# A change to a kernel

A Trainium2 kernel in raw Bass. Each change is traced through the code before it is run; then its result is given, and at the end why.

## The inputs

From the reference program:

~~~python
kernel_name = 'mk_xattn_ffn_d2_seqx_r8_3bed34'
~~~

The reference program's inputs, by name, type and shape:

~~~text
x: float32 [8, 256, 128]
ctx_1024: float32 [8, 256, 128]
L0_xattn_w_out: float32 [128, 128]
L0_xattn_b_out: float32 [128]
L0_ffn_Wr: float32 [128, 8]
L0_ffn_W1: float32 [8, 128, 512]
L0_ffn_W2: float32 [8, 512, 128]
L1_xattn_W_Q: float32 [128, 128]
L1_xattn_b_Q: float32 [128]
L1_xattn_W_K: float32 [128, 128]
L1_xattn_b_K: float32 [128]
L1_xattn_W_V: float32 [128, 128]
L1_xattn_b_V: float32 [128]
L1_xattn_W_O: float32 [128, 128]
L1_xattn_b_O: float32 [128]
L1_ffn_w_gate: float32 [384, 128]
L1_ffn_w_up: float32 [384, 128]
L1_ffn_w_down: float32 [128, 384]
~~~

## The kernel

This version passes the check below. Parts that the changes do not touch are left out, as marked.

~~~python
from contextlib import ExitStack
import concourse.bass as bass
from concourse import mybir
ALU = mybir.AluOpType
ACT = mybir.ActivationFunctionType
AX = mybir.AxisListType
F32 = mybir.dt.float32
BF16 = mybir.dt.bfloat16
I32 = mybir.dt.int32
I16 = mybir.dt.int16
U16 = mybir.dt.uint16
P = 128
B, S, D = 8, 256, 128
H, DK = 16, 8
NT = B * S // P
TPB = S // P
PAIRS = H // 2
QUADS = H // 4
E8 = 8
HID = 512
HC = HID // P
REG = B * S + P
MT = NT + E8 - 1
FF = 384
FC = FF // P
BLK = 32
EPS = 1e-5
ACT_QMAX = 2.0 ** 15 - 1.0
W_QMAX = 2.0 ** 3 - 1.0
TINY = 1e-12
Q_SLOT = (0, 0, 0, 1, 1, 2)
K_SLOT = (0, 1, 2, 0, 1, 0)
SLOTS = len(Q_SLOT)
SROW = 2 * DK
SROWS = SLOTS * SROW
MROW = P - 2 * 3
RING = 4
ISQ = float(DK) ** -0.5
MAGIC = 1.5 * 2.0 ** 23
NB = FC * B * S // 512
def emit(nc, A, out):
    ctx = ExitStack()
    with ctx:
        def sb(name, shape, dt=F32):
            return ctx.enter_context(nc.sbuf_tensor(name, shape, dt))
        sems = {}
        def sm(name, i=""):
            key = f"{name}_{i}"
            if key not in sems:
                sems[key] = ctx.enter_context(nc.semaphore(key))
            return sems[key]
        PER_LAYER = dict(ln_step=15 * (B + 6), st_done=8 * B, exp_done=8 * B, a_done=16 * B, red_done=16 * B, pv_done=4 * B,
                         parts_ready=B, q_evac=2 * B, mt_evac=B, mt_done=B, mx_ready=B, v_ready=B, xn_ready=B,
                         xn2_ready=B, t_done=B, ot_evac=B, ont_done=B, ont_evac=B, ott_done=B, norm_done=B,
                         y_done=B, x_done=B,
                         q_loaded=16 * SLOTS * (B // RING), m_loaded=16 * (B // 2))
        def upto(name, L, n, i=""):
            return sm(name, i), n + L * PER_LAYER[name]
        T, V, G, C = nc.tensor, nc.vector, nc.gpsimd, nc.scalar
        ident = sb("ident", [P, P])
        identb = sb("identb", [P, P], BF16)
        ones = sb("ones", [P, P])
        before = sb("before", [P, P])
        x = sb("x", [P, NT, D])
        xn = sb("xn", [P, NT, D])
        ctxt = sb("ctxt", [P, NT, D])
        v1 = sb("v1", [P, NT, D])
        kstack = sb("kstack", [P, RING, 2, PAIRS, S], BF16)
        qstack = sb("qstack", [P, RING, PAIRS, S], BF16)
        qparts = sb("qparts", [P, 2, 3, S], BF16)
        qf = sb("qf", [P, 2, S])
        qr = sb("qr", [P, S])
        xnt = sb("xnt", [P, S])
        ex = sb("ex", [P, 4, 2, TPB, S])
        vpad = sb("vpad", [P, 2, TPB, H, 32])
        mx = sb("mx", [P, 2, TPB, 2, PAIRS])
        mr = sb("mr", [P, TPB, 2, PAIRS])
        mparts = sb("mparts", [P, TPB, 2, 3, PAIRS], BF16)
        mt = sb("mt", [2 * 3 * PAIRS, 2, S], BF16)
        ot = sb("ot", [P, 2, S])
        rec = sb("rec", [P, TPB, H])
        on = sb("on", [P, TPB, D])
        ont = sb("ont", [P, S])
        xsb = ot[:, :, :].rearrange("p a (b d) -> p (a b) d", b=2)
        xst = ont[:, :].rearrange("p (a t) -> p a t", a=2)
        ysb = on
        wo = [sb("wo0", [P, D]), sb("wo1", [P, D])]
        bo = [sb("bo0", [P, D]), sb("bo1", [P, D])]
        wq = sb("wq", [P, D])
        wk = sb("wk", [P, D])
        wv = sb("wv", [P, D])
        bv = sb("bv", [P, D])
        bqk = sb("bqk", [P, 2])
        stat = sb("stat", [P, 2, 4, 6])
        mv = sb("mv", [P, 2, 4, 2])
        nw = sb("nw", [P, 2, 4, 4])
        nmr = sb("nmr", [P, 2, 4])
        w12 = sb("w12", [P, E8 * 2 * HID])
        c28 = sb("c28", [P, 7168])
        ctx_t = c28[:, 0:2048]
        kr = c28[:, 2048:4096]
        kp = c28[:, 4096:7168].bitcast(BF16).rearrange("p (c t) -> p c t", c=3)
        t2 = sb("t2", [P, S])
        wr = sb("wr", [P, E8])
        epri = sb("epri", [P, E8])
        tidx = sb("tidx", [P, MT])
        lg = sb("lg", [P, NT, E8])
        v8 = sb("v8", [P, NT, E8])
        oh = sb("oh", [P, NT, E8])
        run = sb("run", [P, NT + 1, E8])
        tmp = sb("tmp", [P, NT, E8])
        m1 = sb("m1", [P, NT])
        posf = sb("posf", [P, NT])
        ebase = sb("ebase", [P, NT])
        gate = sb("gate", [P, NT])
        ntile = sb("ntile", [P, E8])
        ntile_i = sb("ntile_i", [P, E8], I16)
        cnt = sb("cnt", [P, E8])
        cnt_i = sb("cnt_i", [P, E8], I32)
        incl = sb("incl", [P, E8])
        excl = sb("excl", [P, E8])
        slot = sb("slot", [P, NT], I32)
        gslot = sb("gslot", [P, NT], I32)
        cmp_ = sb("cmp_", [P, MT, E8])
        texpf = sb("texpf", [P, MT])
        toff = sb("toff", [P, MT])
        texp = sb("texp", [P, MT], I32)
        tbase = sb("tbase", [P, MT], I32)
        zt = sb("zt", [P, D])
        hg = sb("hg", [P, 2, HID])
        w3 = sb("w3", [P, 3 * FF])
        w3t = sb("w3t", [P, 3 * FF])
        w3i = sb("w3i", [P, 3 * FF], I16)
        wam = sb("wam", [P, 3 * FF // BLK])
        wrs = sb("wrs", [P, 3 * FF // BLK])
        sc = sb("sc", [P, 64])
        am = sb("am", [P, 5, NB])
        ex_flat = ex[:, :, :, :, :].rearrange("p a b c d -> p (a b c d)")
        neg = ex_flat[0:3 * RING, 0:PAIRS * S // 2].bitcast(BF16)
        kst_f = kstack[:, :, :, :, :].rearrange("p a b c d -> p (a b c d)").bitcast(F32)
        qst_f = qstack[:, :, :, :].rearrange("p a b c -> p (a b c)").bitcast(F32)
        kd = [nc.dram_tensor(f"kd{i}", (SROWS, PAIRS, B * S), BF16, kind="Internal").ap() for i in range(2)]
        xs_d = nc.dram_tensor("xs_d", (E8 * REG + P, D), F32, kind="Internal").ap()
        ys_d = nc.dram_tensor("ys_d", (MT * P, D), F32, kind="Internal").ap()
        ps = [ctx.enter_context(nc.psum_tensor(f"ps{i}", [P, 512], F32)) for i in range(8)]
        st_bank = [[ps[0], ps[1]], [ps[2], ps[3]]]
        a_bank = [ps[4], ps[5]]
        o_bank, misc = ps[6], ps[7]
        x_v = A["x"].rearrange("b (t p) d -> p (b t) d", p=P)
        c_v = A["ctx_1024"].rearrange("b (t p) d -> p (b t) d", p=P)
        chains = {}
        def link(eng, ins, name):
            chains[name] = chains.get(name, 0) + 1
            ins.then_inc(sm(name), 1)
            eng.wait_ge(sm(name), chains[name])
        def perm(ap):
            return ap.rearrange("a (p r d) -> a d r p", r=2, d=DK)
        def as_perm(ap):
            return ap.rearrange("a (d r p) -> a d r p", r=2, d=DK)
        def flat(ap):
            return ap.rearrange("p a b -> p (a b)")
        def keys0_pe(pe):
            pe.wait_ge(sm("ident"), 1)
            keys0_chunks_pe(pe, (0, 1))
        def keys0_chunks_pe(pe, chunks):
            for c in chunks:
                pe.wait_ge(sm("cperm"), 4 * c + 4)
                for t in range(4):
                    last = T.transpose(ps[c][:, P * t:P * t + P], xn[:, 4 * c + t, :], ident[:, :])
                last.then_inc(sm("p_k", 0), 1)
        def keys1_pe(pe):
            pe.wait_ge(*upto("exp_done", 0, 8 * B))
            for c in range(4):
                for t in range(4):
                    last = T.transpose(ps[c][:, P * t:P * t + P], ctxt[:, 4 * c + t, :], ident[:, :])
                last.then_inc(sm("p_ct"), 1)
            pe.wait_ge(sm("ld_w"), 16 * 12)
            for c in range(4):
                pe.wait_ge(sm("a_ct"), c + 1)
                T.matmul(ps[c][:, :], wk[:, :], ctx_t[:, 512 * c:512 * c + 512], start=True, stop=True).then_inc(sm("p_k", 1), 1)
        def keys1_act(act):
            for c in range(4):
                act.wait_ge(sm("p_ct"), c + 1)
                C.copy(ctx_t[:, 512 * c:512 * c + 512], ps[c][:, :]).then_inc(sm("a_ct"), 1)
            act.wait_ge(sm("ld_w"), 16 * 12)
            act.wait_ge(sm("kd_stored", 0), 16 * SLOTS)
            for c in range(4):
                act.wait_ge(sm("p_k", 1), c + 1)
                for dst in (kr[:, 512 * c:512 * c + 512], kp[:, 0, 512 * c:512 * c + 512]):
                    C.activation(dst, ps[c][:, :], ACT.Identity, bias=bqk[:, 1:2]).then_inc(sm("a_k", 1), 1)
        def keys0_dve(dve, c):
            L, col = 0, slice(512 * c, 512 * c + 512)
            dve.wait_ge(sm("a_k", L), c + 1)
            link(dve, V.tensor_tensor(kr[:, col], ps[c][:, :], kp[:, 0, col], ALU.subtract), "dve_chain")
            link(dve, V.tensor_copy(kp[:, 1, col], kr[:, col]), "dve_chain")
            V.tensor_tensor(kp[:, 2, col], kr[:, col], kp[:, 1, col], ALU.subtract).then_inc(sm("d_k", L), 1)
        def keys_sp(sp, L):
            for i in range(SLOTS):
                keys_slot_sp(sp, L, i, slice(2 * S if L == 0 else 0, B * S), "kd_stored")
        def keys_slot_sp(sp, L, i, tokens, done):
            chunks = tokens.stop // 512 if tokens.stop > 512 else 1
            sp.wait_ge(sm("a_k", L), chunks * (1 + L))
            sp.wait_ge(sm("d_k", L), chunks)
            sp.dma_start(kd[L][SROW * i:SROW * i + SROW, :, tokens].rearrange("q p t -> (q p) t"), kp[:, K_SLOT[i], tokens]).then_inc(sm(done, L), 16)
        def values1_pe(pe, c):
            pe.wait_ge(sm("a_k", 1), 2 * c + 2)
            for t in range(4):
                k = P * (4 * c + t)
                last = T.matmul(ps[c][:, P * t:P * t + P], ctx_t[:, k:k + P], wv[:, :], start=(t == 0), stop=(t == 3), skip_group_check=True)
            last.then_inc(sm("p_v1"), 1)
        def values1_dve(dve, c):
            dve.wait_ge(sm("p_v1"), c + 1)
            V.tensor_tensor(v1[:, 4 * c:4 * c + 4, :], ps[c][:, :].rearrange("p (t d) -> p t d", t=4),
                            bv[:, :].unsqueeze(1).to_broadcast([P, 4, D]), ALU.add).then_inc(sm("d_v1"), 1)
        def prologue_sp(sp):
            for i in range(4):
                sp.dma_start(ctxt[:, 4 * i:4 * i + 4, :], c_v[:, 4 * i:4 * i + 4, :]).then_inc(sm("ld_ctx", i), 16)
            sp.wait_ge(sm("neg"), 1)
            sp.wait_ge(sm("kzero"), 4)
            for r in range(2):
                k = MROW + 3 * r
                sp.dma_start(kstack[k:k + 3, :, r, :, :].rearrange("k a p t -> k a (p t)"), neg).then_inc(sm("neg_stored"), 16)
            sp.wait_ge(sm("qzero"), 2)
            for n in range(2):
                for i in range(SLOTS):
                    keys_slot_sp(sp, 0, i, slice(S * n, S * n + S), ("kd_first", "kd_second")[n])
        def first_keys_sp(sp):
            sp.wait_ge(sm("kd_first", 0), 16 * SLOTS)
            for r in range(2):
                sp.dma_start(kstack[r:SROWS:2, 0, r, :, :], kd[0][r:SROWS:2, :, 0:S]).then_inc(sm("k_first"), 16)
        def prologue_act(act):
            act.dma_start(x[:, 0:4, :], x_v[:, 0:4, :]).then_inc(sm("ld_x", 0), 16)
            act.dma_start(x[:, 4:16, :], x_v[:, 4:16, :]).then_inc(sm("ld_x", 1), 16)
            with nc.allow_non_contiguous_dma(reason="two vectors of 128 elements"):
                for i, n in enumerate(("b_q", "b_k")):
                    act.dma_start(bqk[:, i:i + 1], A[n].unsqueeze(1)).then_inc(sm("ld_w"), 16)
            for dst, n in ((wq, "w_q"), (wk, "w_k"), (wv, "L1_xattn_W_V"), (wo[0], "w_out_t"), (wo[1], "L1_xattn_W_O"), (wr, "L0_ffn_Wr")):
                act.dma_start(dst[:, :], A[n]).then_inc(sm("ld_w"), 16)
            for dst, n in ((bo[0], "L0_xattn_b_out"), (bo[1], "L1_xattn_b_O"), (bv, "L1_xattn_b_V")):
                act.dma_start(dst[:, :], A[n].partition_broadcast(P)).then_inc(sm("ld_w"), 16)
            act.dma_start(w3[:, 2 * FF:3 * FF], A["L1_ffn_w_down"]).then_inc(sm("ld_w"), 16)
            keys0_chunks_act(act, (0, 1))
        def keys0_chunks_act(act, chunks):
            for c in chunks:
                act.wait_ge(sm("p_k", 0), c + 1)
                C.copy(kp[:, 0, 512 * c:512 * c + 512], ps[c][:, :]).then_inc(sm("a_k", 0), 1)
        def prologue_pool(pool):
            G.memset(ident[:, :], 0.0).then_inc(sm("pool_chain"), 1)
            chains["pool_chain"] = 1
            pool.wait_ge(sm("pool_chain"), 1)
            G.affine_select(out=ident[:, :], in_=ident[:, :], compare_op=ALU.not_equal, fill=1.0, base=0,
                            pattern=[[-1, P]], channel_multiplier=1).then_inc(sm("ident"), 1)
            for i in (2, 3):
                G.memset(kst_f[:, 2048 * i:2048 * i + 2048], 0.0).then_inc(sm("kzero"), 1)
            for i in range(2):
                G.memset(qst_f[:, 2048 * i:2048 * i + 2048], 0.0).then_inc(sm("qzero"), 1)
            G.memset(ones[:, :], 1.0).then_inc(sm("consts"), 1)
            G.memset(zt[:, :], 0.0).then_inc(sm("consts"), 1)
            G.memset(run[:, 0, :], 0.0).then_inc(sm("consts"), 1)
            G.iota(epri[:, :], [[-1, E8]], base=E8, channel_multiplier=0, allow_small_or_imprecise_dtypes=True).then_inc(sm("consts"), 1)
            G.iota(tidx[:, :], [[1, MT]], base=0, channel_multiplier=0, allow_small_or_imprecise_dtypes=True).then_inc(sm("consts"), 1)
            pool.wait_ge(sm("ident"), 1)
            G.tensor_copy(identb[:, :], ident[:, :]).then_inc(sm("consts"), 1)
            pool.wait_ge(sm("consts"), 6)
            G.affine_select(out=before[:, :], in_=ones[:, :], compare_op=ALU.is_gt, fill=0.0, base=0, pattern=[[1, P]],
                            channel_multiplier=-1).then_inc(sm("consts"), 1)
        def prologue_pool_late(pool):
            link(pool, G.memset(vpad[:, :, :, :, :], 0.0), "pool_chain")
            for q in range(QUADS):
                o = 9 * (q % 3) + DK
                last = G.memset(vpad[:, :, :, 4 * q:4 * q + 4, o:o + 1], 1.0)
            link(pool, last, "pool_chain")
        def prologue_dve(dve):
            V.memset(neg, -1.0).then_inc(sm("neg"), 1)
            for i in (0, 1):
                V.memset(kst_f[:, 2048 * i:2048 * i + 2048], 0.0).then_inc(sm("kzero"), 1)
            cperm_dve(dve, range(8))
        def cperm_dve(dve, tiles):
            for t in tiles:
                if t % 4 == 0:
                    dve.wait_ge(sm("ld_ctx", t // 4), 16)
                V.tensor_copy(as_perm(xn[:, t, :]), perm(ctxt[:, t, :])).then_inc(sm("cperm"), 1)
        first_b, last_b = -5, B + 5
        steps = [(b, s) for b in range(first_b, last_b) for s in range(8)]
        LNB = -4
        def ok(b):
            return 0 <= b < B
        def transposed_at(b, s):
            return b + 3 if s == (3 if b < 0 else 6) and ok(b + 3) else None
        def queries_at(b, s):
            return b + 3 if s == (3 if b < 0 else 7) and ok(b + 3) else None
        def parts_at(b, s):
            n = b + 3 if b < 0 else b + 2
            return n if s == (1 if b < -1 else 4 if b < 0 else 0) and ok(n) and (b < 0 or n >= 3) else None
        def scores_at(b, s):
            g = 8 * b + s + 12
            return g // 8, g % 8
        def ln_cols(b):
            return (0 if ok(b + 4) else 2), (4 if ok(b - 2) else 2)
        def attention_sp(sp, L):
            for b, s in steps:
                if L == 0 and (b, s) == (-3, 0):
                    first_keys_sp(sp)
                n = b + 3 if b < 0 else b + 2
                if s == 0 and ok(n) and (b < 0 or n >= 3) and (L == 1 or b >= -2):
                    if n >= RING:
# ... lines 307 to 309 left out
                    if L == 1 or n > 0:
                        sp.wait_ge(sm("kd_second" if L == 0 and n == 1 else "kd_stored", L), 16 * SLOTS)
                        for r in range(2):
                            sp.dma_start(kstack[r:SROWS:2, n % RING, r, :, :], kd[L][r:SROWS:2, :, S * n:S * n + S]).then_inc(sm(f"k_loaded{L}", n % RING), 16)
                n = parts_at(b, s) if b != -1 else 2 if s == 7 else None
                if n is not None:
                    sp.wait_ge(*upto("parts_ready", L, n + 1))
# ... lines 317 to 332 left out
        def attention_pool(pool, L):
            vsrc = ctxt if L == 0 else v1
            def pl(ins):
                link(pool, ins, "pool_chain")
            for b, s in steps:
                if s == 2 and ok(b + 3):
# ... lines 339 to 343 left out
                    for i in range(2):
                        t = 2 * n + i
                        dst = xn[:, t, :]
                        last = G.tensor_scalar(as_perm(dst) if L == 0 else dst, perm(x[:, t, :]) if L == 0 else x[:, t, :],
                                               nw[:, k, 1, i:i + 1], nmr[:, k, i:i + 1], ALU.mult, ALU.add)
                    pl(last)
                    if L == 0 and n == 0:
                        pool.wait_ge(sm("ld_w"), 16 * 12)
                    G.tensor_tensor(x[:, 2 * n:2 * n + 2, :], x[:, 2 * n:2 * n + 2, :],
                                    bo[L][:, :].unsqueeze(1).to_broadcast([P, 2, D]), ALU.add).then_inc(sm("xn_ready"), 1)
                if L == 0 and (b, s) == (-2, 6):
                    prologue_pool_late(pool)
                if s == 3 and ok(b + 1):
# ... lines 357 to 359 left out
                    elif L == 0:
                        pool.wait_ge(sm("ld_ctx", 0), 16)
                    else:
                        pool.wait_ge(*upto("pv_done", 0, 4 * B))
                        pool.wait_ge(sm("d_v1"), 4)
# ... lines 365 to 391 left out
                if L == 0 and s == 5 and ok(b - 3):
                    n = b - 3
                    pool.wait_ge(sm("oh_done"), n + 1)
                    pl(G.tensor_tensor(run[:, 2 * n + 1, :], run[:, 2 * n, :], oh[:, 2 * n, :], ALU.add))
                    G.tensor_tensor(run[:, 2 * n + 2, :], run[:, 2 * n + 1, :], oh[:, 2 * n + 1, :], ALU.add).then_inc(sm("run_done"), 1)
                    pool.wait_ge(sm("run_done"), n + 1)
                if L == 1 and s == 6 and b < B - 6:
                    for t in range(0 if b == first_b else 2 * b + 12, 2 * b + 14):
                        G.indirect_dma_start(out=ctxt[:, t, :], out_offset=None, in_=ys_d,
                                             in_offset=bass.IndirectOffsetOnAxis(ap=gslot[:, t:t + 1], axis=0)).then_inc(sm("gathered", t // 2), 16)
                if s == 7 and ok(b - 2):
                    n = b - 2
# ... lines 404 to 419 left out
        def attention_act(act, L):
            for b, s in steps:
# ... lines 422 to 430 left out
                if n is not None:
                    act.wait_ge(*upto("t_done", L, n + 1))
                    if L == 0:
                        if n >= 2:
                            act.wait_ge(*upto("parts_ready", L, n - 1))
                            act.wait_ge(*upto("q_loaded", L, 96 * ((n - 2) // RING + 1), (n - 2) % RING))
                        C.copy(qf[:, n % 2, :], misc[:, 0:S]).then_inc(sm("q_evac"), 1)
                        C.copy(qparts[:, n % 2, 0, :], misc[:, 0:S]).then_inc(sm("q_evac"), 1)
                    else:
                        C.copy(xnt[:, :], misc[:, 0:S]).then_inc(sm("xnt_evac"), 1)
                n = queries_at(b, s)
                if L == 1 and n is not None:
                    act.wait_ge(sm("qp_done"), n + 1)
                    if n >= 2:
                        act.wait_ge(*upto("parts_ready", L, n - 1))
                        act.wait_ge(*upto("q_loaded", L, 96 * ((n - 2) // RING + 1), (n - 2) % RING))
                    C.activation(qf[:, n % 2, :], misc[:, 0:S], ACT.Identity, bias=bqk[:, 0:1]).then_inc(sm("q_evac"), 1)
                    C.activation(qparts[:, n % 2, 0, :], misc[:, 0:S], ACT.Identity, bias=bqk[:, 0:1]).then_inc(sm("q_evac"), 1)
                if L == 0 and (b, s) == (-3, 6):
                    keys0_chunks_act(act, (2, 3))
                if L == 0 and s == 0 and ok(b - 3):
                    act.wait_ge(sm("t2_done"), b - 2)
                    C.copy(t2[:, :], misc[:, 0:S]).then_inc(sm("t2_evac"), 1)
                if L == 0 and s == 1 and ok(b - 3):
                    n = b - 3
                    act.wait_ge(sm("lg_done"), n + 1)
                    C.copy(lg[:, 2 * n:2 * n + 2, :], misc[:, 0:2 * E8].rearrange("p (t e) -> p t e", t=2)).then_inc(sm("lg_evac"), 1)
                if s == 1 and ok(b - 1):
                    act.wait_ge(*upto("pv_done", L, 4 * b))
# ... lines 460 to 462 left out
                if s == 3 and ok(b - 1):
                    act.wait_ge(*upto("ont_done", L, b))
                    C.copy(ont[:, :], misc[:, 0:S]).then_inc(sm("ont_evac"), 1)
                if s == 5 and ok(b + 1):
                    n = b + 1
# ... lines 468 to 470 left out
                    if L == 0 and n == 0:
                        act.wait_ge(sm("neg_stored"), 16 * 2)
                    C.copy(mt[:, n % 2, :], misc[0:48, 0:S]).then_inc(sm("mt_evac"), 1)
        ln_steps = [0]
        def ln_dve(dve, L, b, u):
# ... lines 476 to 483 left out
            if u == 0:
                for i in range(c0, c1):
                    t = 2 * (b + 4) + i if i < 2 else 2 * (b - 2) + i - 2
                    if i == 0 and L == 0:
                        dve.wait_ge(sm("ld_x", 0 if b + 4 < 2 else 1), 16)
                    if i == 2:
                        dve.wait_ge(*upto("x_done", L, b - 1))
# ... lines 491 to 501 left out
            elif u == 4:
                if ok(b + 2):
                    dve.wait_ge(*upto("xn_ready", L, b + 3))
                if ok(b - 4):
                    dve.wait_ge(*upto("xn2_ready", L, b - 3))
                last = V.tensor_scalar(y.bitcast(I32), a.bitcast(I32), -1.0, float(0x5F3759DF), ALU.mult, ALU.add)
            elif u < 14:
                if u % 3 == 2:
                    last = V.tensor_tensor(a, y, y, ALU.mult)
                elif u % 3 == 0:
                    last = V.tensor_tensor(a, a, hv, ALU.mult)
                else:
                    last = V.scalar_tensor_tensor(y, a, 1.5, y, ALU.add, ALU.mult)
            else:
                last = V.scalar_tensor_tensor(nmr[:, b % 2, c], mv[:, b % 2, c, 0], -1.0, y, ALU.mult, ALU.mult)
            last.then_inc(sm("ln_step"), 1)
        def attention_dve(dve, L):
            def dl(ins):
                link(dve, ins, "dve_chain")
            for b, s in steps:
                n, p = scores_at(b, s)
                if L == 1 and s == 7 and ok(b + 5):
                    m = b + 5
                    dve.wait_ge(sm("gathered", m), 32)
                    for t in (2 * m, 2 * m + 1):
                        last = V.scalar_tensor_tensor(x[:, t, :], ctxt[:, t, :], gate[:, t:t + 1], x[:, t, :], ALU.mult, ALU.add)
                    last.then_inc(sm("combined"), 1)
                for r in range(2):
                    if ok(n):
                        u = 16 * n + 2 * p + r
                        dve.wait_ge(*upto("a_done", L, u + 1))
                        if n >= 2:
                            dve.wait_ge(*upto("mx_ready", L, n - 1))
                        V.reduce_max(mx[:, n % 2, :, r, p], a_bank[r][:, :].rearrange("q (t k) -> q t k", t=2), AX.X).then_inc(sm("red_done"), 1)
                    if ok(b + 4) or ok(b - 2):
                        ln_dve(dve, L, b, 2 * s + r)
# ... lines 538 to 547 left out
                if L == 0 and (b, s) == (-3, 5):
                    cperm_dve(dve, range(8, NT))
                if L == 0 and (b, s) in ((-3, 6), (-3, 7), (-2, 0)):
                    keys0_dve(dve, 8 * b + s + 24 - 5)
# ... lines 552 to 557 left out
                if L == 0 and s in (2, 3, 4) and ok(b - 3):
                    m = b - 3
                    tt = slice(2 * m, 2 * m + 2)
                    if s == 2:
                        dve.wait_ge(sm("top"), m + 1)
                        if m == 0:
                            dve.wait_ge(sm("consts"), 7)
                        dl(V.tensor_tensor(tmp[:, tt, :], lg[:, tt, :], v8[:, tt, 0:1].to_broadcast([P, 2, E8]), ALU.is_equal))
                        V.tensor_tensor(tmp[:, tt, :], tmp[:, tt, :], epri[:, :].unsqueeze(1).to_broadcast([P, 2, E8]), ALU.mult).then_inc(sm("pri"), 1)
                    elif s == 3:
                        dve.wait_ge(sm("pri"), m + 1)
                        V.reduce_max(m1[:, tt], tmp[:, tt, :], AX.X).then_inc(sm("first"), 1)
                    else:
                        dve.wait_ge(sm("first"), m + 1)
                        V.tensor_tensor(oh[:, tt, :], tmp[:, tt, :], m1[:, tt].unsqueeze(2).to_broadcast([P, 2, E8]), ALU.is_equal).then_inc(sm("oh_done"), 1)
                if L == 0 and s == 7 and ok(b - 3):
                    m = b - 3
                    tt = slice(2 * m, 2 * m + 2)
                    dve.wait_ge(sm("pos_done"), m + 1)
                    V.tensor_tensor(tmp[:, tt, :], misc[:, 0:2 * E8].rearrange("p (t e) -> p t e", t=2), oh[:, tt, :], ALU.mult).then_inc(sm("pos_evac"), 1)
                    if m == B - 1:
                        V.tensor_copy(cnt[:, :], misc[:, 2 * E8:3 * E8]).then_inc(sm("pos_evac"), 1)
                if L == 0 and s == 0 and ok(b - 4):
                    m = b - 4
                    tt = slice(2 * m, 2 * m + 2)
                    dve.wait_ge(sm("pos_evac"), m + 1)
                    V.reduce_sum(posf[:, tt], tmp[:, tt, :], AX.X).then_inc(sm("pos_red"), 1)
                if L == 1 and s == 0 and ok(b - 3):
                    m = b - 3
                    dve.wait_ge(*upto("xn2_ready", 1, m + 1))
                    V.reduce_max(am[:, 4, m:m + 1], flat(xn[:, 2 * m:2 * m + 2, :]), AX.X, apply_absolute_value=True).then_inc(sm("x_amax"), 1)
                if s == 2 and ok(b - 1):
                    dve.wait_ge(*upto("ott_done", L, b))
                    if b >= 2:
                        dve.wait_ge(*upto("ont_done", L, b - 1))
                    q4 = misc[:, :].rearrange("q (t a j c) -> q t a j c", t=2, a=2, j=4)
                    den_a = [q4[:, t, 0, :, 0:27].rearrange("q j (r c) -> q j r c", c=9) for t in range(2)]
                    for t in range(2):
                        V.reciprocal(rec[:, t, 0:12].rearrange("q (r j) -> q j r", j=4), den_a[t][:, :, :, DK])
                        last = V.reciprocal(rec[:, t, 12:16], q4[:, t, 1, :, DK])
                    dl(last)
                    for t in range(2):
                        V.tensor_tensor(on[:, t, 0:96].rearrange("q (r j d) -> q j r d", j=4, d=DK), den_a[t][:, :, :, 0:DK],
                                        rec[:, t, 0:12].rearrange("q (r j) -> q j r", j=4).unsqueeze(3).to_broadcast([P, 4, 3, DK]), ALU.mult)
                        last = V.tensor_tensor(on[:, t, 96:128].rearrange("q (j d) -> q j d", d=DK), q4[:, t, 1, :, 0:DK],
                                               rec[:, t, 12:16].unsqueeze(2).to_broadcast([P, 4, DK]), ALU.mult)
                    last.then_inc(sm("norm_done"), 1)
                if s == 4 and ok(b - 1):
                    dve.wait_ge(*upto("y_done", L, b))
                    xx = x[:, 2 * b - 2:2 * b, :]
                    V.tensor_tensor(xx, misc[:, 0:S].rearrange("p (t d) -> p t d", t=2), xx, ALU.add).then_inc(sm("x_done"), 1)
        def attention_pe(pe, L):
            free = []
            def take():
                for s_, v in free:
                    pe.wait_ge(s_, v)
                free.clear()
            for b, s in steps:
                if ok(b):
                    n = 8 * b + s
                    if s == 0:
                        pe.wait_ge(*upto("m_loaded", L, 16 * (b // 2 + 1), b % 2))
                    if n >= 2:
                        pe.wait_ge(*upto("exp_done", L, n - 1))
                    for r in range(2):
                        for t in range(TPB):
                            last = T.matmul(st_bank[n % 2][r][:, S * t:S * t + S], kstack[:, b % RING, r, s, P * t:P * t + P],
                                            qstack[:, b % RING, s, :], start=(t == 0), stop=(t == 1), skip_group_check=True)
                    last.then_inc(sm("st_done"), 1)
                n, p = scores_at(b, s)
                if ok(n):
                    if p == 0:
                        pe.wait_ge(*upto("q_loaded", L, 96 * (n // RING + 1), n % RING))
                        if L == 0 and n == 0:
                            pe.wait_ge(sm("k_first"), 32)
                        elif L == 0:
                            pe.wait_ge(sm(f"k_loaded{L}", n % RING), 32 * (n // RING + (n % RING > 0)))
                        else:
                            pe.wait_ge(sm(f"k_loaded{L}", n % RING), 32 * (n // RING + 1))
                    for r in range(2):
                        u = 16 * n + 2 * p + r
                        if u >= 2:
                            pe.wait_ge(*upto("red_done", L, u - 1))
                        for t in range(TPB):
                            last = T.matmul(a_bank[r][:, S * t:S * t + S], qstack[0:MROW, n % RING, p, P * t:P * t + P],
                                            kstack[0:MROW, n % RING, r, p, :], start=(t == 0), stop=(t == 1), skip_group_check=True)
                        last.then_inc(sm("a_done"), 1)
                if s == 1 and ok(b - 1) or s in (3, 5, 7) and ok(b):
                    n, q = (b - 1, 3) if s == 1 else (b, (s - 3) // 2)
                    pe.wait_ge(*upto("exp_done", L, 8 * n + 2 * q + 2))
                    if q == 0:
                        pe.wait_ge(*upto("v_ready", L, n + 1))
                        if n >= 1:
                            pe.wait_ge(*upto("ot_evac", L, n))
                    for t in range(TPB):
                        for j in range(4):
                            h = 4 * q + j
                            last = T.matmul(o_bank[32 * j:32 * j + 32, S * (q // 3):S * (q // 3) + S], vpad[:, n % 2, t, h, :],
                                            ex[:, (8 * n + 2 * q + j // 2) % 4, j % 2, t, :],
                                            start=(q in (0, 3) and t == 0), stop=(q in (2, 3) and t == 1), skip_group_check=True)
                    last.then_inc(sm("pv_done"), 1)
                if L == 0 and s == 0 and ok(b - 3):
                    n = b - 3
                    pe.wait_ge(*upto("xn2_ready", 0, n + 1))
                    take()
                    for t in range(TPB):
                        last = T.transpose(misc[:, P * t:P * t + P], xn[:, 2 * n + t, :], ident[:, :])
                    last.then_inc(sm("t2_done"), 1)
                    free.append((sm("t2_evac"), n + 1))
                if L == 0 and s == 1 and ok(b - 3):
                    n = b - 3
                    take()
                    for t in range(TPB):
                        last = T.matmul(misc[:, E8 * t:E8 * t + E8], t2[:, P * t:P * t + P], wr[:, :], start=(t == 0), stop=(t == 1), skip_group_check=True)
                    last.then_inc(sm("lg_done"), 1)
                    free.append((sm("lg_evac"), n + 1))
                if s == 2 and ok(b - 1):
                    pe.wait_ge(*upto("ot_evac", L, b))
                    take()
                    for t in range(TPB):
                        for a in range(2):
                            k = 2 * t + a
                            last = T.transpose(misc[:, P * k:P * k + P], ot[:, a, P * t:P * t + P], ident[:, :])
                    last.then_inc(sm("ott_done"), 1)
                    free.append(upto("norm_done", L, b))
                if s == 3 and ok(b - 1):
                    take()
                    for t in range(TPB):
                        last = T.transpose(misc[:, P * t:P * t + P], on[:, t, :], ident[:, :])
                    last.then_inc(sm("ont_done"), 1)
                    free.append(upto("ont_evac", L, b))
                if s == 4 and ok(b - 1):
                    take()
                    for t in range(TPB):
                        last = T.matmul(misc[:, P * t:P * t + P], ont[:, P * t:P * t + P], wo[L][:, :],
                                        start=(t == 0), stop=(t == 1), skip_group_check=True)
                    last.then_inc(sm("y_done"), 1)
# ... lines 695 to 715 left out
                if L == 1 and n is not None:
                    take()
                    T.matmul(misc[:, 0:S], wq[:, :], xnt[:, :], start=True, stop=True).then_inc(sm("qp_done"), 1)
                    free.append(upto("q_evac", L, 2 * n + 2))
                if L == 0 and s == 7 and ok(b - 3):
# ... lines 721 to 730 left out
                    last.then_inc(sm("pos_done"), 1)
                    free.append((sm("pos_evac"), n + 1 if n < B - 1 else B + 1))
            take()
        t_bank, h_bank, y_bank = ps[4], [ps[5], ps[6]], ps[7]
        def wbuf(i):
            return ex_flat[:, 2 * HID * (i % 4):2 * HID * (i % 4) + 2 * HID]
        def experts_sp(sp):
# ... lines 738 to 744 left out
            sp.wait_ge(sm("xs_zeroed_pool"), 16 * 2)
            sp.wait_ge(sm("scattered"), 16 * NT)
            sp.wait_ge(sm("tab_ready"), 1)
            for i in range(MT + 5):
                if i < MT:
# ... lines 750 to 759 left out
        def experts_pool(pool):
# ... lines 761 to 771 left out
            pool.wait_ge(sm("y_stored", 1), 16 * (MT // 2))
            pool.wait_ge(sm("tab_ready"), 1)
        def experts_act(act):
            act.wait_ge(sm("gdiff"), 1)
# ... lines 776 to 790 left out
                    act.wait_ge(sm("h_done"), i + 1)
                    if i >= 2:
                        act.wait_ge(sm("ye_done"), i - 1)
                    C.activation(hg[:, i % 2, :], h_bank[i % 2][:, :], ACT.Gelu).then_inc(sm("g_done"), 1)
                if i == 16:
                    for k in range(3):
                        act.wait_ge(sm("wt_done"), k + 1)
                        C.copy(w3t[:, FF * k:FF * k + FF], ps[k][:, 0:FF]).then_inc(sm("wt_evac"), 1)
        def tables_dve(dve):
            def dl(ins):
                link(dve, ins, "dve_chain")
            dve.wait_ge(sm("pos_evac"), B + 1)
            V.tensor_copy(cnt_i[:, :], cnt[:, :]).then_inc(sm("cnt_ready"), 1)
            V.tensor_tensor(gate[:, :], v8[:, :, 1], v8[:, :, 0], ALU.subtract).then_inc(sm("gdiff"), 1)
            dl(V.tensor_scalar(ntile_i[:, :], cnt[:, :], 1.0 / P, 0.5 - 0.5 / P, ALU.mult, ALU.add))
            dl(V.tensor_copy(ntile[:, :], ntile_i[:, :]))
            dl(V.tensor_copy(incl[:, :], ntile[:, :]))
            for e in range(1, E8):
                dl(V.tensor_tensor(incl[:, e:e + 1], incl[:, e - 1:e], ntile[:, e:e + 1], ALU.add))
            dl(V.tensor_tensor(cmp_[:, :, :], incl[:, :].unsqueeze(1).to_broadcast([P, MT, E8]), tidx[:, :].unsqueeze(2).to_broadcast([P, MT, E8]), ALU.is_le))
            V.reduce_sum(texpf[:, :], cmp_[:, :, :], AX.X).then_inc(sm("texpf"), 1)
            dve.wait_ge(sm("texpf"), 1)
            dl(V.tensor_tensor(cmp_[:, :, :], cmp_[:, :, :], ntile[:, :].unsqueeze(1).to_broadcast([P, MT, E8]), ALU.mult))
            dl(V.reduce_sum(toff[:, :], cmp_[:, :, :], AX.X))
            dl(V.tensor_tensor(toff[:, :], tidx[:, :], toff[:, :], ALU.subtract))
            dl(V.tensor_scalar(toff[:, :], toff[:, :], float(P), None, ALU.mult))
            dl(V.scalar_tensor_tensor(toff[:, :], texpf[:, :], float(REG), toff[:, :], ALU.mult, ALU.add))
            dl(V.tensor_scalar(tbase[:, :], toff[:, :], float(E8 * REG), None, ALU.min))
            dl(V.tensor_scalar(texp[:, :], texpf[:, :], float(E8 - 1), None, ALU.min))
            dl(V.tensor_tensor(excl[:, :], incl[:, :], ntile[:, :], ALU.subtract))
            dl(V.tensor_scalar(excl[:, :], excl[:, :], float(P), None, ALU.mult))
            dve.wait_ge(sm("pos_red"), B)
            dl(V.tensor_tensor(tmp[:, :, :], oh[:, :, :], excl[:, :].unsqueeze(1).to_broadcast([P, NT, E8]), ALU.mult))
            dl(V.reduce_sum(rec[:, 0, :], tmp[:, :, :], AX.X))
            V.tensor_tensor(gslot[:, :], posf[:, :], rec[:, 0, :], ALU.add).then_inc(sm("tab_ready"), 1)
        def experts_dve(dve):
            def dl(ins):
                link(dve, ins, "dve_chain")
            tables_dve(dve)
            dve.wait_ge(sm("gexp"), 1)
            dl(V.tensor_scalar(gate[:, :], gate[:, :], 1.0, None, ALU.add))
            V.reciprocal(gate[:, :], gate[:, :]).then_inc(sm("gate_ready"), 1)
            dve.wait_ge(sm("ld_e"), 16 * (2 * E8 + 2))
            dve.wait_ge(*upto("pv_done", 0, 4 * B))
            for i in range(MT + 2):
                if i < MT:
                    if i >= 4:
                        dve.wait_ge(sm("ye_done"), i - 3)
                    e = dve.value_load(texp[0:1, i:i + 1], min_val=0, max_val=E8 - 1)
                    V.tensor_copy(wbuf(i), w12[:, bass.ds(e * (2 * HID), 2 * HID)]).then_inc(sm("w_copied"), 1)
                if 5 <= i < 9:
                    values1_dve(dve, i - 5)
                wb = w3[:, :].rearrange("p (n k) -> p n k", k=BLK)
                n3 = 3 * FF // BLK
                if i == 9:
                    dve.wait_ge(sm("ld_w"), 16 * 12)
                    dl(V.reduce_max(wam[:, :], wb, AX.X, apply_absolute_value=True))
                if i == 10:
                    dl(V.tensor_scalar(wam[:, :], wam[:, :], 1.0 / W_QMAX, TINY, ALU.mult, ALU.max))
                    dl(V.reciprocal(wrs[:, :], wam[:, :]))
                if i == 11:
                    dl(V.tensor_tensor(w3i[:, :].rearrange("p (n k) -> p n k", k=BLK), wb, wrs[:, :].unsqueeze(2).to_broadcast([P, n3, BLK]), ALU.mult))
                if i == 12:
                    V.tensor_tensor(wb, w3i[:, :].rearrange("p (n k) -> p n k", k=BLK), wam[:, :].unsqueeze(2).to_broadcast([P, n3, BLK]), ALU.mult).then_inc(sm("wq_done"), 1)
                if i >= 2:
                    k = i - 2
                    dve.wait_ge(sm("ye_done"), k + 1)
                    if k >= 2:
                        dve.wait_ge(sm("y_stored", k % 2), 16 * (k // 2))
                    V.tensor_copy(ysb[:, k % 2, :], y_bank[:, 0:P]).then_inc(sm("ye_evac"), 1)
# ... lines 861 to 904 left out
        def gb(i):
            return kst_f[:, 512 * i:512 * i + 512]
        def ub(i):
            return u_blocks[i]
        def gib(i):
            return gi[:, 512 * i:512 * i + 512]
        def uib(i):
            return ui[:, 512 * i:512 * i + 512]
        def col(i):
            return sc[:, i:i + 1]
        def ff_sp(sp):
            o_v = out.rearrange("b (t p) d -> p (b t) d", p=P)
            for c in range(4):
                sp.wait_ge(sm("out_ready"), c + 1)
                sp.dma_start(o_v[:, 4 * c:4 * c + 4, :], x[:, 4 * c:4 * c + 4, :]).then_inc(sm("stored"), 16)
            sp.wait_ge(sm("stored"), 64)
        def ff_pool(pool):
            def gmax(k):
                pool.wait_ge(sm("max_own"), k + 1)
                G.partition_all_reduce(col(k + 8), col(k), P, bass.bass_isa.ReduceOp.max).then_inc(sm("max_all"), 1)
            gmax(0)
            gmax(1)
            gmax(2)
            gmax(3)
            gmax(4)
        def ff_act(act):
# ... lines 931 to 933 left out
            def evac(i):
                act.wait_ge(sm("gu_done"), i + 1)
                C.copy(gb(i) if i < NB else ub(i - NB), ps[i % 4][:, :]).then_inc(sm("gu_evac"), 1)
            for i in range(NB + 2):
                evac(i)
            act.wait_ge(sm("scales"), 1)
            for i in range(NB + 2):
                if i < NB:
                    C.activation(gib(i), gb(i), ACT.Copy, scale=col(17)).then_inc(sm("gi_done"), 1)
                if 1 <= i <= NB:
                    act.wait_ge(sm("gi_done"), i)
                    if i >= 5:
                        act.wait_ge(sm("sq_done"), (i - 5) // 2 + 1 if i % 2 else (i - 4) // 2)
                        act.wait_ge(sm("sq_act"), (i - 4) // 2)
                    C.activation(sig[(i - 1) % 4], gib(i - 1), ACT.Sigmoid, scale=col(16)).then_inc(sm("sg_done"), 1)
# ... lines 949 to 967 left out
        def up_int(act, i):
            if i == 0:
                act.wait_ge(sm("scales"), 2)
            C.activation(uib(i), ub(i), ACT.Copy, scale=col(19)).then_inc(sm("ui_done"), 1)
        def ff_dve(dve):
            def dl(ins):
                link(dve, ins, "dve_chain")
            def scale_of(m, true, dst, n):
                dl(V.tensor_tensor(col(m), col(m), col(true), ALU.mult))
                dl(V.tensor_scalar(col(dst), col(m), 1.0 / ACT_QMAX, TINY, ALU.mult, ALU.max))
                dl(V.reciprocal(col(dst + 1), col(dst)))
                V.tensor_tensor(col(dst + 1), col(dst + 1), col(true), ALU.mult).then_inc(sm("scales"), 1)
                dve.wait_ge(sm("scales"), n)
            dve.wait_ge(sm("x_amax"), B)
            V.reduce_max(col(0), am[:, 4, 0:B], AX.X).then_inc(sm("max_own"), 1)
            dve.wait_ge(sm("max_all"), 1)
            dl(V.tensor_scalar(col(14), col(8), 1.0 / ACT_QMAX, TINY, ALU.mult, ALU.max))
            dl(V.reciprocal(col(15), col(14)))
            for t in range(4):
                V.tensor_scalar(xn[:, 4 * t:4 * t + 4, :], xn[:, 4 * t:4 * t + 4, :], col(15), MAGIC, ALU.mult, ALU.add).then_inc(sm("xq_done"), 1)
            def amax(k, i, src):
                return V.reduce_max(am[:, k, i:i + 1], src, AX.X, apply_absolute_value=True)
# ... lines 990 to 992 left out
            dl(last)
            V.reduce_max(col(1), am[:, 0, 0:NB], AX.X).then_inc(sm("max_own"), 1)
            for i in range(2):
                dve.wait_ge(sm("gu_evac"), NB + i + 1)
# ... lines 997 to 999 left out
            def product(i):
                if i % 2:
                    dve.wait_ge(sm("sq_act"), i // 2 + 1)
                else:
                    dve.wait_ge(sm("sq_done"), i // 2 + 1)
                V.tensor_tensor(gb(i), gib(i), sq[i % 4], ALU.mult).then_inc(sm("p_done"), 1)
            for i in range(NB):
# ... lines 1007 to 1010 left out
                if i == 5:
                    dl(last)
                    V.reduce_max(col(2), am[:, 1, 0:NB], AX.X).then_inc(sm("max_own"), 1)
                if i == 7:
                    dve.wait_ge(sm("max_all"), 3)
# ... lines 1016 to 1029 left out
            dl(V.tensor_scalar(col(24), col(16), 1.0 / 65536.0, None, ALU.mult))
            V.reduce_max(col(3), am[:, 2, 0:NB], AX.X).then_inc(sm("max_own"), 1)
            dve.wait_ge(sm("max_all"), 4)
            scale_of(11, 24, 20, 3)
# ... lines 1034 to 1042 left out
            dl(V.tensor_tensor(col(25), col(20), col(18), ALU.mult))
            V.reduce_max(col(4), am[:, 3, 0:NB], AX.X).then_inc(sm("max_own"), 1)
            dve.wait_ge(sm("max_all"), 5)
            scale_of(12, 25, 22, 4)
            for i in range(NB):
                V.tensor_scalar(gb(i), ub(i), col(23), MAGIC, ALU.mult, ALU.add).then_inc(sm("o_magic"), 1)
            for c in range(4):
                down_dve(dve, c)
        def down_dve(dve, c):
            dve.wait_ge(sm("d_done"), c + 1)
            V.scalar_tensor_tensor(x[:, 4 * c:4 * c + 4, :], ps[4 + c][:, :].rearrange("p (t d) -> p t d", t=4), col(22),
                                   x[:, 4 * c:4 * c + 4, :], ALU.mult, ALU.add).then_inc(sm("out_ready"), 1)
        def ff_pe(pe):
            pe.wait_ge(*upto("exp_done", 1, 8 * B))
# ... lines 1057 to 1064 left out
            for i in range(2 * NB):
                k, j = i // NB, i % NB
                n, c = j // FC, j % FC
                pe.wait_ge(sm("xt_evac"), n + 1 if i < NB else 4)
                if i >= 4:
                    pe.wait_ge(sm("gu_evac"), i - 3)
# ... lines 1071 to 1081 left out
            def _(sp):
                prologue_sp(sp)
                attention_sp(sp, 0)
                experts_sp(sp)
                attention_sp(sp, 1)
                ff_sp(sp)
            @block.gpsimd
            def _(pool):
                prologue_pool(pool)
                attention_pool(pool, 0)
                experts_pool(pool)
                attention_pool(pool, 1)
                ff_pool(pool)
            @block.scalar
            def _(act):
                prologue_act(act)
                attention_act(act, 0)
                experts_act(act)
                attention_act(act, 1)
                ff_act(act)
            @block.vector
            def _(dve):
                prologue_dve(dve)
                attention_dve(dve, 0)
                experts_dve(dve)
                attention_dve(dve, 1)
                ff_dve(dve)
            @block.tensor
            def _(pe):
                keys0_pe(pe)
                attention_pe(pe, 0)
                experts_pe(pe)
                attention_pe(pe, 1)
                ff_pe(pe)
_INS = ["x", "ctx_1024", "L0_xattn_w_out", "L0_xattn_b_out", "L0_ffn_Wr", "L0_ffn_W1", "L0_ffn_W2", "L1_xattn_W_Q", "L1_xattn_b_Q",
        "L1_xattn_W_K", "L1_xattn_b_K", "L1_xattn_W_V", "L1_xattn_b_V", "L1_xattn_W_O", "L1_xattn_b_O", "L1_ffn_w_gate",
        "L1_ffn_w_up", "L1_ffn_w_down"]
def kernel(**inputs):
# ... lines 1120 to 1132 left out
    for name, a in laid.items():
        arrays[f"in_{name}"] = a
        aps[name] = nc.dram_tensor(f"in_{name}", a.shape, _mybir.dt.from_np(a.dtype), kind="ExternalInput").ap()
    out = nc.dram_tensor("out_0", (B, S, D), F32, kind="ExternalOutput").ap()
# ... lines 1137 to 1140 left out
~~~

## The check

Each version is built for the chip and then run in the instruction-level simulator with its race detector on. The run must end, and the outputs must be finite and agree with the reference within bounds. A version can fail by a data race, a semaphore race, a deadlock, NaN or inf, wrong values, a read of memory that it has not written, or a refusal by the build. The simulator fills memory that was never written with NaN and refuses most reads of bytes that still belong to an earlier tile.

## Change 1, to the kernel above

~~~diff
--- before.py
+++ after.py
@@ -59,8 +59,8 @@
         T, V, G, C = nc.tensor, nc.vector, nc.gpsimd, nc.scalar
         ident = sb("ident", [P, P])
         identb = sb("identb", [P, P], BF16)
-        ones = sb("ones", [P, P])
-        before = sb("before", [P, P])
+        ones = sb("ones", [P, P], BF16)
+        before = sb("before", [P, P], BF16)
         x = sb("x", [P, NT, D])
         xn = sb("xn", [P, NT, D])
         ctxt = sb("ctxt", [P, NT, D])
@@ -78,7 +78,7 @@
         mparts = sb("mparts", [P, TPB, 2, 3, PAIRS], BF16)
         mt = sb("mt", [2 * 3 * PAIRS, 2, S], BF16)
         ot = sb("ot", [P, 2, S])
-        rec = sb("rec", [P, TPB, H])
+        rec = sb("rec", [P, TPB * 8, 3])
         on = sb("on", [P, TPB, D])
         ont = sb("ont", [P, S])
         xsb = ot[:, :, :].rearrange("p a (b d) -> p (a b) d", b=2)
@@ -106,8 +106,8 @@
         tidx = sb("tidx", [P, MT])
         lg = sb("lg", [P, NT, E8])
         v8 = sb("v8", [P, NT, E8])
-        oh = sb("oh", [P, NT, E8])
-        run = sb("run", [P, NT + 1, E8])
+        oh = sb("oh", [P, NT, E8], BF16)
+        run = sb("run", [P, NT + 1, E8], BF16)
         tmp = sb("tmp", [P, NT, E8])
         m1 = sb("m1", [P, NT])
         posf = sb("posf", [P, NT])
@@ -267,8 +267,8 @@
         def prologue_pool_late(pool):
             link(pool, G.memset(vpad[:, :, :, :, :], 0.0), "pool_chain")
             for q in range(QUADS):
-                o = 9 * (q % 3) + DK
-                last = G.memset(vpad[:, :, :, 4 * q:4 * q + 4, o:o + 1], 1.0)
+                for o in ((9 * q + DK,) if q < 3 else (DK, 9 + DK, 18 + DK)):
+                    last = G.memset(vpad[:, :, :, 4 * q:4 * q + 4, o:o + 1], 1.0)
             link(pool, last, "pool_chain")
         def prologue_dve(dve):
             V.memset(neg, -1.0).then_inc(sm("neg"), 1)
@@ -592,15 +592,12 @@
                         dve.wait_ge(*upto("ont_done", L, b - 1))
                     q4 = misc[:, :].rearrange("q (t a j c) -> q t a j c", t=2, a=2, j=4)
                     den_a = [q4[:, t, 0, :, 0:27].rearrange("q j (r c) -> q j r c", c=9) for t in range(2)]
-                    for t in range(2):
-                        V.reciprocal(rec[:, t, 0:12].rearrange("q (r j) -> q j r", j=4), den_a[t][:, :, :, DK])
-                        last = V.reciprocal(rec[:, t, 12:16], q4[:, t, 1, :, DK])
-                    dl(last)
+                    dl(V.reciprocal(rec[:, :, :], misc[:, :].rearrange("q (g c) -> q g c", c=32)[:, :, 0:27].rearrange("q g (r c) -> q g r c", c=9)[:, :, :, DK]))
                     for t in range(2):
                         V.tensor_tensor(on[:, t, 0:96].rearrange("q (r j d) -> q j r d", j=4, d=DK), den_a[t][:, :, :, 0:DK],
-                                        rec[:, t, 0:12].rearrange("q (r j) -> q j r", j=4).unsqueeze(3).to_broadcast([P, 4, 3, DK]), ALU.mult)
+                                        rec[:, 8 * t:8 * t + 4, :].unsqueeze(3).to_broadcast([P, 4, 3, DK]), ALU.mult)
                         last = V.tensor_tensor(on[:, t, 96:128].rearrange("q (j d) -> q j d", d=DK), q4[:, t, 1, :, 0:DK],
-                                               rec[:, t, 12:16].unsqueeze(2).to_broadcast([P, 4, DK]), ALU.mult)
+                                               rec[:, 8 * t + 4:8 * t + 8, 0].unsqueeze(2).to_broadcast([P, 4, DK]), ALU.mult)
                     last.then_inc(sm("norm_done"), 1)
                 if s == 4 and ok(b - 1):
                     dve.wait_ge(*upto("y_done", L, b))
@@ -821,8 +818,8 @@
             dl(V.tensor_scalar(excl[:, :], excl[:, :], float(P), None, ALU.mult))
             dve.wait_ge(sm("pos_red"), B)
             dl(V.tensor_tensor(tmp[:, :, :], oh[:, :, :], excl[:, :].unsqueeze(1).to_broadcast([P, NT, E8]), ALU.mult))
-            dl(V.reduce_sum(rec[:, 0, :], tmp[:, :, :], AX.X))
-            V.tensor_tensor(gslot[:, :], posf[:, :], rec[:, 0, :], ALU.add).then_inc(sm("tab_ready"), 1)
+            dl(V.reduce_sum(texpf[:, 0:NT], tmp[:, :, :], AX.X))
+            V.tensor_tensor(gslot[:, :], posf[:, :], texpf[:, 0:NT], ALU.add).then_inc(sm("tab_ready"), 1)
         def experts_dve(dve):
             def dl(ins):
                 link(dve, ins, "dve_chain")
~~~

### Trace

1. The hunks in order.
   - `ones` and `before` become BF16, [P, 128].
   - `rec` becomes `[P, TPB * 8, 3]`, 48 fp32 per partition in place of 32.
   - `oh` [P, 16, 8] and `run` [P, 17, 8] become BF16.
   - `prologue_pool_late` writes 1.0 at columns 8, 17 and 26 of `vpad` for q = 3, where only column 8 was written.
   - In `attention_dve` at s = 2, four reciprocals become one over all of `misc`, and the two multiplies index `rec` by group.
   - `tables_dve` moves its 16-element scratch from `rec[:, 0, :]` to `texpf[:, 0:NT]`.

2. `ones` and `before`. `G.memset(ones[:, :], 1.0)` writes 1.0, exact in bf16, and counts into `consts`. `pool.wait_ge(sm("consts"), 6)` requires four memsets or iotas more than `ones` and zero, that is ones, zt, run, epri, tidx and identb: six increments, all before `before` is made. `affine_select` then reads bf16 and writes bf16, values 0 or 1. Both are SBUF operands on GpSimd, and the seventh `consts` increment still follows. The DVE wait for 7 at m = 0 is untouched.

3. Could the PE meet mixed operand types? The position matmuls lie in lines 721 to 730, left out. The names that printed code prepares for them are `before`, `ones`, `oh` and `run`, and all four change to BF16 together. No printed use of `ones` other than the `affine_select` exists. A hidden use against an fp32 operand cannot be judged. PSUM stays fp32, as the Trainium skill on PSUM requires of a matmul output, so the sums of these small whole-number products are exact up to 2048.

4. Are the bf16 values exact? `oh` is the result of `ALU.is_equal`, 0 or 1. `run` starts at 0 through `G.memset(run[:, 0, :], 0.0)` and adds one `oh` per tile, so an entry is at most 16 after the last tile (n = 7 writes index 16). bf16 holds integers through 256. The largest `run` entry is thus exact. `tmp = misc * oh` has an fp32 output, one PSUM input and one bf16 SBUF input; VectorE computes in fp32 and converts each stream. `oh * excl` likewise writes fp32 `tmp`. The reductions read fp32 and write fp32, so no low-precision sum arises there. The `run` additions are elementwise, not reductions.

5. Ordering of `oh` and `run`. DVE increments `oh_done`, and Pool waits `oh_done >= n + 1`. The first addition is linked through `pl`, the second increments `run_done`, and Pool waits on it. For n = 0 it reads index 0 and writes 1 and 2; for n = 7 it reads 14 and writes 15 and 16. Both fit 17 entries. No increment or wait changes.

6. `vpad` ones. For q = 0, 1, 2 the column is 8, 17, 26, identical to the earlier `9 * (q % 3) + DK`. For q = 3 the tuple is (8, 17, 26). Column 26 is inside the width of 32. Six memsets run instead of four, and only the last is linked. Can an earlier one be overtaken? The full-zero memset is linked, and the six write disjoint heads or columns with the same partitions on each core. The Trainium skill on GPSIMD says that each core serves its own 16 partitions and moves on as it finishes its share, so on any core the sixth share follows the other five; the wait on the sixth instruction therefore covers them all. The per-batch value writes are in omitted lines. The column of ones had to survive them before as well, and for q < 3 the zeros beside it had to survive too because three quads accumulate there. For q = 3, columns 9 and up had no such reader earlier, so a wider write is only excluded by unseen code; the values are eight wide by DK.

7. Do columns 17 and 26 of the a = 1 half get real data? For q = 3 the matmul takes `vpad[:, n % 2, t, h, :]`, all 32 columns, into `o_bank[32j:32j+32, 256:512]`, with start at t = 0. Output rows 8, 17 and 26 of each 32 become the sum of exponentials for head 12 + j. The q = 0 to 2 groups write columns 0 to 255. The four transposes write all 512 columns of `misc` at k = 2t + a. So every denominator read is a positive sum, not 0, and no inf comes from the three unneeded entries. `vpad[:, :, ...]` covers both buffers and both t, so odd batches and layer 1 see the same ones.

8. The single reciprocal. `misc` viewed as `(g c)` with c = 32 has 16 groups, g = 8t + 4a + j, which matches `q4`'s `(t a j c)`. Taking 0:27, splitting by 9 and indexing DK gives [P, 16, 3] at columns 32g + 9r + 8. The last is 32 * 15 + 26 = 506, within 512. The output `rec[:, :, :]` is [P, 16, 3] fp32 in SBUF. One tensor input from PSUM is legal for VectorE. The wait on `ott_done` covers the whole bank, and `dl` holds the multiplies until the reciprocal completes.

9. The multiplies. For t = 0, `rec[:, 0:4, :]` is a = 0, j = 0..3, r = 0..2, in the order of `den_a[t][:, :, :, 0:DK]`, [P, 4, 3, 8]. For t = 1 it is groups 8 to 11. The a = 1 part uses groups 4 to 7 and 12 to 15 at r = 0, which is column 8, the genuine denominator. Shapes [P, 4] widened to [P, 4, 8] match. On the next batch, does the write to `rec` pass the old reads? The last read increments `norm_done`; the PE's `take()` waits on it before the transposes into `misc`, and the next `ott_done` follows, which DVE awaits. That order closes the reuse.

10. `texpf` scratch. MT = 23 and NT = 16, so 0:16 fits. Its printed readers are `toff` by `scalar_tensor_tensor` and `texp` by `tensor_scalar`, both linked by `dl` before the new write. `dl` after `reduce_sum` precedes the `gslot` read. Tile indices for the experts come from `texp`, already written. Whether an omitted expert line reads `texpf` is not shown; the printed expert code loads `texp`. Removing the scratch from `rec` is also required by its new shape, and no printed `rec[:, 0, :]` remains.

11. Chain counts: `link` counts calls, and one `dl` stands where one stood at s = 2 and one in `tables_dve`. Space shrinks overall, since 64 bytes of `rec` are outweighed by 512 bytes saved on `ones` and `before`.

12. The riskiest new access is the reciprocal over a = 1, r = 1 and 2, closed by the q = 3 memset loop `(DK, 9 + DK, 18 + DK)`. Remaining doubt is confined to omitted uses of the retyped buffers. The forecast is a pass.

Verdict before the run: it passes the check (chance of passing: 86 in 100).

### Result

The version passed the check.

## Why change 1 passed

A near version failed with a data race:

~~~text
RaceCondition: Single-core race (core 0)
WRITE(ebase) without proper synchronization with prior op READ(ebase) which is Pool instruction #193, but this WRITE is only synchronized with Pool instructions through #190.
Prior Instruction I-1201 :  PL TensorCopy wait:S[pool_chain_]>=73 out=[dt.int32@slot_set+12:[[16, 128], [1, 2]]] in=[dt.float32@ebase_set+12:[[16, 128], [1, 2]]]  update:S[pool_chain_]++1
Current Instruction I-3874 : DVE TensorReduce wait:S[dve_chain_]>=51 out=[dt.float32@ebase_set:[[16, 128], [1, 16]]] in=[dt.float32@tmp_set:[[128, 128], [8, 16], [1, 8]]] op=AluOpType.add axis=AxisListType.X  update:S[dve_chain_]++1
~~~

From that version to this one:

~~~diff
--- before.py
+++ after.py
@@ -819,6 +819,6 @@
             dve.wait_ge(sm("pos_red"), B)
             dl(V.tensor_tensor(tmp[:, :, :], oh[:, :, :], excl[:, :].unsqueeze(1).to_broadcast([P, NT, E8]), ALU.mult))
-            dl(V.reduce_sum(ebase[:, :], tmp[:, :, :], AX.X))
-            V.tensor_tensor(gslot[:, :], posf[:, :], ebase[:, :], ALU.add).then_inc(sm("tab_ready"), 1)
+            dl(V.reduce_sum(texpf[:, 0:NT], tmp[:, :, :], AX.X))
+            V.tensor_tensor(gslot[:, :], posf[:, :], texpf[:, 0:NT], ALU.add).then_inc(sm("tab_ready"), 1)
         def experts_dve(dve):
             def dl(ins):
~~~

The easiest place to break is the moved scratch in `tables_dve`. The new shape `rec[:, :, :]`, [P, 16, 3], leaves `rec[:, 0, :]` with 3 elements, too few for the sixteen sums. The change moves them to another buffer, whose earlier readers must be finished before `V.reduce_sum` overwrites it.

The near version took `ebase`. The message names the pair: Pool `TensorCopy` I-1201 reads `ebase`, and DVE `TensorReduce` I-3874 writes it while synchronized with Pool only through #190, not #193. The nearby waits, `dve_chain` and `pos_red`, are incremented by DVE alone in the printed code, so they cannot order a Pool read. The rule comes from the message: a write must be ordered after every prior read of the same bytes on another engine.

This version writes `texpf[:, 0:NT]`. In the printed code `texpf` is written and read by DVE only. Its two earlier readers, the `toff` `scalar_tensor_tensor` and the `texp` `tensor_scalar`, are each inside `dl(...)`, so both are complete before the overwrite. Sixteen of 23 elements are used, and `dl` again orders the sum before the `gslot` add.

The reciprocal over all of `misc` holds for another reason: `(DK, 9 + DK, 18 + DK)` gives the fourth quad's spare columns a real sum. No run shown isolates that line.

The trace in hindsight. The forecast was right. Step 10 decided the risk the near run exposes: it listed both `texpf` readers and the `dl` that completes each. It did not say that they share the writer's engine, and step 12 ranked the reciprocal as riskier. Three details are false, and none changes the forecast. Step 7 speaks of three unneeded entries, but each a = 1 group has two, columns 17 and 26, since column 8 is the genuine denominator. Step 2 counts four memsets or iotas beside `ones` and `zt`, but the one for `identb` is a `tensor_copy`. Step 10 calls the move out of `rec` required, but only the slice `rec[:, 0, :]` became too small; `rec` as a whole holds 48 elements. Step 3 rested on the unseen position matmuls, step 6 on the unseen value writes to `vpad`, step 7 on the unseen evacuation into `ot`, and step 10 on unseen expert lines. The pass settles most of these doubts for the simulator: operand types were accepted, the outputs were finite and correct, and no unseen reader of `texpf` raced. The printed code never reads the spare reciprocals, so finite outputs alone do not show that those entries were finite. A chip was not run.

To carry over. When a scratch result is moved into an existing buffer, list that buffer's earlier readers on every engine and check that the writer waits for each; a wait on the writer's own chain does not order another engine's read.
